# A change to a kernel

A Trainium2 kernel in raw Bass. Each change is traced through the code before it is run; then its result is given, and at the end why.

## The inputs

From the reference program:

~~~python
kernel_name = 'mk_decoder_preln_d1_seqx_r2_4d025f'
~~~

The reference program's inputs, by name, type and shape:

~~~text
x: float32 [32, 224, 512]
ctx_1024: float32 [32, 750, 512]
L0_attn_Wq: float32 [512, 512]
L0_attn_Wk: float32 [512, 512]
L0_attn_Wv: float32 [512, 512]
L0_attn_Wff: float32 [512, 512]
L0_attn_bff: float32 [512]
L0_xattn_Wk: float32 [512, 512]
L0_xattn_Wv: float32 [512, 512]
L0_xattn_bv: float32 [512]
L0_xattn_Wq: float32 [512, 512]
L0_xattn_bq: float32 [512]
L0_xattn_Wo: float32 [512, 512]
L0_xattn_bo: float32 [512]
L0_ffn_q_proj_w: float32 [128, 512]
L0_ffn_router_w: float32 [48, 128]
L0_ffn_aux_keys: float32 [2048, 128]
L0_ffn_aux_values: float32 [2048, 512]
L0_ffn_reliability_mask: float32 [2048]
L0_ffn_unc_w1: float32 [128, 512]
L0_ffn_unc_b1: float32 [128]
L0_ffn_unc_w2: float32 [1, 128]
L0_ffn_unc_b2: float32 [1]
L0_ffn_gate_w1: float32 []
L0_ffn_gate_bias: float32 []
~~~

## The kernel

This version passes the check below. Parts that the changes do not touch are left out, as marked.

~~~python
from contextlib import ExitStack
import concourse.bass as bass
from concourse import mybir
F32 = mybir.dt.float32
F32R = mybir.dt.float32r
I32 = mybir.dt.int32
U32 = mybir.dt.uint32
ALL = slice(None)
ALU = mybir.AluOpType
ACT = mybir.ActivationFunctionType
AX_X = mybir.AxisListType.X
AX_XY = mybir.AxisListType.XY
P = 128
B, S, D = 32, 224, 512
C = D // P
T, R = 2, S // 2
H = 16
DH = D // H
HB = P // DH
NB = H // HB
SK = 750
KC = 6
KP = SK // KC
HK = SK // 2
N, K8, RD = 2048, 8, 48
# ... lines 26 to 33 stand in the diff
BANK = 512
EPS = 1e-5
# ... lines 36 to 86 stand in the diff
         ("W", "keys", 1),)
SETUP = {1: (("W", "keys", 2),),
         2: (("W", "keys", 3),),
         3: (("W", "router", 0), ("W", "route", 0), ("W", "m2", 0),),
# ... lines 91 to 95 left out
FILL = {}
JOBS = {"A": 0, "X": 0, "F": 0}
for _s, _step, _arg in ORDER:
    if (_s, _step) in FILLS:
# ... lines 100 to 106 stand in the diff
    stack = ExitStack()
    with stack:
        def sb(name, shape, dt=F32):
            return stack.enter_context(nc.sbuf_tensor(name, shape, dt))
# ... lines 111 to 118 left out
        wff_at = (nc.sbuf_base + 31) // 32 * 32
        wffT = (sb("wff_hi", [P, C, D], F32R), sb("wff_lo", [P, C, D], F32R))
        over_wff = nc.alloc_sbuf_tensor_at("over_wff", [P, 2 * C, D], F32, offset=wff_at)
        m1 = sb("m1", [P, C * D])
# ... lines 123 to 129 stand in the diff
        bvc, bqc, gb = (sb(n, [P, C]) for n in ("bvc", "bqc", "gb"))
        b1c, w2c = sb("b1c", [P, 1]), sb("w2c", [P, 1])
        b2c, gwc, gbc = (sb(n, [R, 1]) for n in ("b2c", "gwc", "gbc"))
        spread = sb("spread", [P, S])
# ... lines 134 to 143 left out
        rsum = sb("rsum", [R, NB, T, HB])
        pa = sb("pa", [R, T, HB, S])
        paT = sb("paT", [R, T, HB, S])
        oT = (sb("oT_hi", [P, C, S], F32R), nc.alloc_sbuf_tensor_at("oT_lo", [P, C, S], F32R, offset=centered_at))
        big = sb("big", [P, C * SK])
        cxT = big[:, :].rearrange("p (c k) -> p c k", c=C)
        x1 = sb("x1", [R, T, D])
# ... lines 151 to 164 left out
        xa = nc.alloc_sbuf_tensor_at("xa", [R, T, D], F32, offset=pT_at)
        pxT = pT[0:KP, :, :]
        xnfT = pT[:, 0:C, :]
        xmax = sb("xmax", [R, T])
# ... lines 169 to 175 stand in the diff
        ntop = sb("ntop", [R, T])
        idx = sb("idx", [R, T, K8], U32)
        wt = sb("wt", [R, T, K8])
        wsum = sb("wsum", [R, T])
        vg = sb("vg", [R, SLOTS, KG, D])
# ... lines 181 to 188 left out
        gate = sb("gate", [R, B * T])
# ... lines 190 to 192 left out
        psA = stack.enter_context(nc.psum_tensor("psA", [P, BANKS["A"], BANK], F32))
# ... lines 194 to 196 left out
        banks, jobs = BANKS, JOBS
        full = {s: [sem(f"{s}_full{k}") for k in range(n)] for s, n in banks.items()}
        drained = {s: [sem(f"{s}_drained{k}") for k in range(n)] for s, n in banks.items()}
# ... lines 200 to 204 left out
        setup_full, setup_drained = sem("setup_full"), sem("setup_drained")
        const_step, const_ready = sem("const_step"), sem("const_ready")
        small_step, setup_hi, keys_split = sem("small_step"), sem("setup_hi"), sem("keys_split")
        waited = sem("waited")
        x_loaded, xt_loaded, xr_loaded, ctx_loaded, cxT_loaded = (sem(f"{n}_loaded") for n in ("x", "xt", "xr", "ctx", "cxT"))
        moments_stored, moments_spread, cb_stored = sem("moments_stored"), sem("moments_spread"), sem("cb_stored")
        xt_scaled, xT_split, xr_biased = sem("xt_scaled"), sem("xT_split"), sem("xr_biased")
# ... lines 212 to 214 left out
        sc_searched, top_ready, top_exped = sem("sc_searched"), sem("top_ready"), sem("top_exped")
        gathered = [sem(f"gathered{k}") for k in range(SLOTS)]
        summed, agg_stored = sem("summed"), sem("agg_stored")
        xT_hi, qk_hi, rq_hi, uT_hi, oT_hi = (sem(f"{n}_hi") for n in ("xT", "qk", "rq", "uT", "oT"))
        m2_hi, wff_hi, wff_split = sem("m2_hi"), sem("wff_hi"), sem("wff_split")
        small_loaded, mask_loaded = sem("small_loaded"), sem("mask_loaded")
# ... lines 221 to 224 left out
        def wait(eng, s, value):
            if not (isinstance(value, int) and value <= 0):
                eng.wait_ge(s, value)
        def apart(eng):
            eng.sem_inc(waited, 1)
        def bank(s, j):
            return ps[s][:, j % banks[s], :]
# ... lines 232 to 238 left out
        def wait_free(eng, s, j, b):
            wait(eng, drained[s][j % banks[s]], nth(s, j, b))
        def wait_full(eng, s, j, b):
            wait(eng, full[s][j % banks[s]], nth(s, j, b) + 1)
        def wait_drained(eng, s, j, b):
            wait(eng, drained[s][j % banks[s]], nth(s, j, b) + 1)
# ... lines 245 to 271 left out
        def row(t, b):
            return t[b, :, :] if isinstance(b, int) else t[bass.ds(b, 1), :, :].rearrange("a s d -> (a s) d")
# ... lines 274 to 281 left out
        def columns(a, b):
            return a[:, T * b:T * b + T] if isinstance(b, int) else a[:, bass.ds(T * b, T)]
        def weight(a):
            return a[:, 0:C * D].rearrange("p (c d) -> p c d", c=C)
# ... lines 286 to 292 stand in the diff
        over_d = gT[:, 1, 0:P]
        bv_rows = xnxT[:, :, 0:R]
        m1v = weight(m1)
        CENTERED = 3
        KEYED, ROUTED = CENTERED + 4, CENTERED + 5
        WEIGHED, BIASED = ROUTED + 4, ROUTED + 5
        FOLDED, FILLED = BIASED + 4, BIASED + 5
# ... lines 300 to 307 left out
        late += [va[:, :, :, :].rearrange("p t h d -> p t (h d)")] + [over_wff[0:R, T * n:T * n + T, :] for n in range(4)]
# ... lines 309 to 314 left out
        GATED = (slice(0, T * (B - 1)), slice(T * (B - 1), T * B))
# ... lines 316 to 322 left out
        def _(sp):
# ... lines 324 to 326 left out
            def load_ctx(b):
                src = row(ctx, b).rearrange("(p j) d -> p j d", j=KC)
                for part in (slice(0, R), slice(R, KP)):
# ... lines 330 to 336 left out
                sp.wait_ge(split, 2 * C)
                sp.dma_start(xwv, rows(x_wv)).then_inc(wv_loaded, 16)
                sp.dma_start(xwk, rows(x_wk)).then_inc(wk_loaded, 16)
# ... lines 340 to 348 stand in the diff
                sp.wait_ge(setup_drained, BIASED)
                sp.dma_start(big[:, :], row(ctx_t, 0)).then_inc(cxT_loaded, 16)
                sp.dma_start(cb_dram, cb[0:1, :]).then_inc(cb_stored, 16)
            def first_ctx(*_):
                sp.wait_ge(setup_drained, FILLED)
                load_ctx(0)
            def next_cxT(b, t):
                if t == 0 or (isinstance(b, int) and b == B - 1):
                    return
                wait_full(sp, "X", FILL["X", "score", 1] + 1, b)
                sp.dma_start(big[:, :], row(ctx_t, b + 1)).then_inc(cxT_loaded, 16)
            def next_ctx(b, part):
                if part == 0 or (isinstance(b, int) and b == B - 1):
                    return
                wait_full(sp, "X", FILL["X", "mix", 1], b)
                if not (isinstance(b, int) and b + 3 >= B):
                    load_x(b + 3)
                load_ctx(b + 1)
            def store_moments(b, _):
                sp.wait_ge(steps["N"], N_STEPS * (b + 1))
                sp.dma_start(row(moments_dram, b), rstd["N"][:, :]).then_inc(moments_stored, 16)
                if isinstance(b, int) and b < 2:
                    load_x(b + 1)
            def spread_moments(b, _):
                sp.wait_ge(moments_stored, 16 * (b + 1))
                wait(sp, xt_scaled, b)
                sp.dma_start(spread[:, :], row(moments_dram, b).rearrange("r t -> (r t)").partition_broadcast(P))\
                    .then_inc(moments_spread, 16)
            def next_xt(b, _):
# ... lines 378 to 387 stand in the diff
                    return
                wait_drained(sp, "X", FILL["X", "out", T - 1], b - 1)
                sp.dma_start(x1[:, :, :], tiles(row(x, b))).then_inc(xr_loaded, 16)
# ... lines 391 to 394 left out
            def store_base(b, _):
                if isinstance(b, int) and b >= WHOLE:
# ... lines 397 to 399 left out
            def store_agg(b, c):
                if c % PARTS == PARTS - 1 and not (isinstance(b, int) and b >= DIRECT):
# ... lines 402 to 404 left out
            def load_agg(_, n):
# ... lines 406 to 408 left out
                elif k < 8:
                    wait_full(sp, "A", FILL["A", "qk", NB - 1], B - 1)
                elif k < 12:
                    wait_full(sp, "A", FILL["A", "value", 0] + 2 * T - 1, B - 1)
# ... lines 413 to 419 stand in the diff
                    wait_full(sp, "X", FILL["X", "score", 1] + 1, B - 1)
                elif k < 24:
                    wait_full(sp, "X", FILL["X", "mix", 1], B - 1)
# ... lines 423 to 426 left out
            pipeline(sp, {("Z", "load"): load_agg, ("Z", "scale"): store_whole, ("W", "split"): after_split, ("W", "keys"): after_keys,
                          ("W", "cb"): first_cxT, ("W", "gb"): first_ctx,
                          ("X", "score"): next_cxT, ("X", "mix"): next_ctx, ("N", "norm"): store_moments,
                          ("N", "spread"): spread_moments, ("N", "center"): next_xt, ("X", "enter"): entered, ("R", "load"): next_xr,
                          ("F", "norm"): store_base,
                          ("G", "sum"): store_agg})
# ... lines 433 to 436 left out
        def _(pool):
            nc.gpsimd.memset(ident[:, :], 0.0).then_inc(const_step, 1)
            pool.wait_ge(const_step, 1)
            nc.gpsimd.affine_select(out=ident[:, :], in_=ident[:, :], compare_op=ALU.not_equal, fill=1.0,
                                    base=0, pattern=[[-1, P]], channel_multiplier=1).then_inc(const_ready, 1)
            nc.gpsimd.memset(over_d, 1.0 / D).then_inc(const_ready, 1)
# ... lines 443 to 450 stand in the diff
                pool.dma_start(x1[:, :, :], over_rows(attn_bff), accum_op=ALU.add).then_inc(xr_biased, 16)
            def bias_x1(b, _):
                if isinstance(b, int) and b == 0:
# ... lines 454 to 456 left out
                pool.dma_start(x1[:, :, :], over_rows(cb_dram.rearrange("a d -> (a d)")), accum_op=ALU.add).then_inc(x1_biased, 16)
            def add_base(b, _):
                pool.wait_ge(x2_normed, b + 1)
                dst = x2
                if isinstance(b, int) and b >= WHOLE:
                    dst = base[b]
                    wait_full(pool, "A", FILL["A", "mix", NB - 1], B - 1)
                nc.gpsimd.tensor_tensor(dst[:, :, :], x2[:, :, :], xnf[:, :, :], ALU.add).then_inc(base_ready, 1)
# ... lines 465 to 481 left out
            def add_scaled(_, n):
# ... lines 483 to 487 left out
                pool.dma_start(tiles(row(out, n)), late_tile[n], accum_op=ALU.add).then_inc(late_stored[k], 16)
# ... lines 489 to 492 left out
        def _(act):
# ... lines 494 to 498 left out
            act.dma_start(rwT[:, 0:RD], router_w_t).then_inc(look_up_loaded, 16)
            act.dma_start(rwT[:, LO:RS], router_w_t).then_inc(look_up_loaded, 16)
# ... lines 501 to 512 left out
            act.dma_start(x1[:, :, :], tiles(row(x, 0))).then_inc(xr_loaded, 16)
            def copy_out(s, j, b, dst, src):
                wait_full(act, s, j, b)
                nc.scalar.copy(dst, src).then_inc(drained[s][j % banks[s]], 1)
            def chunks(s, j):
                return bank(s, j)[:, 0:2 * S].rearrange("p (c s) -> p c s", c=2)
            def moments_taken(b):
                outside = isinstance(b, int) and b >= B
                act.wait_ge(steps["N"], N_STEPS * B if outside else N_STEPS * b + 1)
            def turn(s, name, dst):
# ... lines 523 to 529 left out
            def center_hi(b, _):
                act.wait_ge(xt_scaled, b + 1)
                wait_full(act, "A", max(FILL["A", "value", 0] + 2 * T - 1, FILL["A", "qk", NB - 1]), b - 1)
                nc.scalar.copy(xT[0][:, :, :], centered[:, :, :]).then_inc(xT_hi, 1)
            def qk(b, k):
                j = FILL["A", "qk", k]
                wait_full(act, "A", j, b)
                nc.scalar.copy(qkT[0][:, k % 2, :], bank("A", j)[:, 0:2 * S]).then_inc(qk_hi, 1)
            def value(b, _):
# ... lines 539 to 543 left out
            def exp_scores(b, k):
                if k >= 1:
                    wait_full(act, "A", FILL["A", "prob", k - 1] + 2 * T - 1, b)
                for t in range(T):
                    for h in range(HB):
                        if t == 0 and h % 2 == 0:
                            act.wait_ge(a_maxed, 2 * NB * b + 2 * k + h // 2 + 1)
                        last = nc.scalar.activation(pa[:, t, h, :], psA[0:R, h, t * S:(t + 1) * S], ACT.Exp,
                                                    bias=nmax[:, k % 2, h, t:t + 1], accum_out=rsum[:, k, t, h:h + 1])
                        if t == T - 1:
                            last.then_inc(drained["A"][h], 1)
# ... lines 555 to 562 left out
            def mixed(b, k):
                j = FILL["A", "mix", k]
                wait_full(act, "A", j, b)
                nc.scalar.copy(oT[0][:, k, :], bank("A", j)[:, 0:S]).then_inc(oT_hi, 1)
            def query(b, _):
                for j in range(2):
                    job = FILL["X", "query", 0] + j
                    wait_full(act, "X", job, b)
                    if isinstance(b, int) and b == 0:
                        act.wait_ge(setup_drained, FILLED)
# ... lines 573 to 576 left out
                    last.then_inc(drained["X"][job % banks["X"]], 1)
            def x_exp(b, t):
# ... lines 579 to 581 left out
                for j in range(2):
                    job = FILL["X", "score", t] + j
                    nc.scalar.activation(px[:, t, j * HK:(j + 1) * HK], bank("X", job)[0:R, 0:HK], ACT.Exp,
                                         bias=xmax[:, t:t + 1], accum_out=xsum[:, t, j:j + 1])\
                        .then_inc(drained["X"][job % banks["X"]], 1)
            def x_probs_turned(b, t):
                if t == 0:
                    moments_taken(b + 2)
                j = FILL["X", "prob", t]
                copy_out("X", j, b, pxT[:, 0:3, t * R:(t + 1) * R],
                         bank("X", j)[0:KP, 0:3 * R].rearrange("p (j q) -> p j q", j=3))
            def x_mixed(b, part):
                j = FILL["X", "mix", part]
                wait_full(act, "X", j, b)
                nc.scalar.copy(uT[0][:, 2 * part:2 * part + 2, :], chunks("X", j)).then_inc(uT_hi, 1)
            def route(b, _):
                j = FILL["F", "route", 0]
                wait(act, sc_searched, T * b)
# ... lines 600 to 607 stand in the diff
                if half == 0:
                    wait(act, sc_searched, T * b + t)
                for n in (2 * half, 2 * half + 1):
                    j = FILL["F", "score", part] + n % 2
                    copy_out("F", j, b, sc[0:R, n * BANK:(n + 1) * BANK], bank("F", j)[0:R, :])
            def f_top(b, t):
                act.wait_ge(top_ready, T * b + t + 1)
                wait(act, summed, CHUNKS * (b - 1) + PARTS * (t + 1))
                nc.scalar.activation(wt[:, t, :], top[:, t, :], ACT.Exp, bias=ntop[:, t:t + 1],
                                     accum_out=wsum[:, t:t + 1]).then_inc(top_exped, 1)
            def split_hi(_, n):
                act.wait_ge(setup_drained, n + 1)
                for c in range(C):
                    nc.scalar.activation((wqT, wkT, wvT)[n][0][:, c, :], staged[n][:, c, :], ACT.Copy,
                                         scale=float(D) ** -0.5 if n == 0 else 1.0).then_inc(setup_hi, 1)
                if n == 2:
                    act.wait_ge(small_loaded, 16 * SMALL)
            def wff_hi_half(*_):
                act.wait_ge(wff_loaded, 16)
                act.wait_ge(keys_split, 2)
                nc.scalar.copy(wffT[0][:, :, :], wff).then_inc(wff_hi, 1)
            def m2_hi_half(_, c):
                act.wait_ge(setup_full, ROUTED + c + 1)
                nc.scalar.copy(m2[0][:, c, :], spare(ROUTED + c)).then_inc(m2_hi, 1)
            def log_var(*_):
                act.wait_ge(steps["F"], F_STEPS * B - T)
                nc.scalar.activation(var_all[:, :], var_all[:, :], ACT.Ln, bias=1.0, accum_out=lsum[:, :])\
                    .then_inc(log_done, 1)
            def logits(_, part):
                cols = gate[:, GATED[part]]
                wait_drained(act, "F", FILL["F", "learn", 0], B - 2 + part)
                nc.scalar.activation(cols, cols, ACT.Sigmoid, bias=b2c[:, 0:1]).then_inc(logit_done, 1)
                act.wait_ge(clip_ready, 2 * part + 2)
                nc.scalar.activation(cols, cols, ACT.Sigmoid, scale=gwc[:, 0:1], bias=gbc[:, 0:1]).then_inc(gate_ready, 1)
            def scale(_, n):
# ... lines 643 to 649 left out
                for t in range(T):
                    last = nc.scalar.activation(late_tile[n][:, t, :], late_tile[n][:, t, :], ACT.Copy,
                                                scale=gate[:, T * n + t:T * n + t + 1])
# ... lines 653 to 661 left out
        def _(dve):
# ... lines 663 to 669 left out
            def statistics(s, b, src, rstd):
# ... lines 671 to 684 left out
                mark(s, nc.vector.tensor_scalar(rstd.bitcast(I32), ve[s][:, :].bitcast(I32), -0.5, RSQRT_SEED,
                                                ALU.mult, ALU.add))
                for _ in range(3):
# ... lines 688 to 692 left out
                    mark(s, nc.vector.scalar_tensor_tensor(rstd, tmp[s][:, :], 1.5, rstd, ALU.add, ALU.mult))
                settle(s, b)
            def norm(s, b, src, dst, normed):
# ... lines 696 to 699 left out
                last.then_inc(normed, 1)
            def x_moments(b, _):
                dve.wait_ge(x_loaded, 16 * T * (b + 1))
                statistics("N", b, xa, rstd["N"][:, :])
# ... lines 704 to 710 stand in the diff
                for t in range(T):
                    wait_drained(dve, "X", FILL["X", "out", t], b)
                if isinstance(b, int) and b == B - 1:
                    wait_full(dve, "X", FILL["X", "prob", 1] + 1, b)
                else:
                    wait_full(dve, "X", FILL["X", "turn", 0] + 1, b + 1)
                wait(dve, base_ready, b)
                norm("F", b, x2, xnf, x2_normed)
# ... lines 719 to 728 left out
                mark("F", nc.vector.tensor_copy(columns(var_all, b), mv["F"][:, :, 1]))
            def lo(dst, src, hi):
                return nc.vector.tensor_tensor(dst, src, hi.bitcast(F32), ALU.subtract)
# ... lines 732 to 736 left out
            def center_lo(b, _):
                scaled_x(b)
                dve.wait_ge(xT_hi, b + 1)
                lo(xT[1][:, :, :], centered[:, :, :], xT[0][:, :, :]).then_inc(xT_split, 1)
            def qk(b, k):
                j = FILL["A", "qk", k]
                dve.wait_ge(qk_hi, NB * b + k + 1)
                lo(qkT[1][:, k % 2, :], bank("A", j)[:, 0:2 * S], qkT[0][:, k % 2, :]).then_inc(drained["A"][j % banks["A"]], 1)
# ... lines 745 to 751 left out
            def share(b, k):
                if k == 0:
                    count["A"] = 0
                for t in range(T):
                    if t < T - 1:
                        dve.wait_ge(a_exped, NB * b + k + 1)
                    else:
                        for h in range(HB):
                            wait_drained(dve, "A", head_job(k, h), b)
                    mark("A", nc.vector.reciprocal(rsum[:, k, t, :], rsum[:, k, t, :]))
                    settle("A", b)
                    nc.vector.tensor_tensor(pa[:, t, :, :], pa[:, t, :, :],
# ... lines 764 to 776 stand in the diff
                nc.vector.tensor_reduce(xmax[:, t:t + 1], psX[0:R, :, 0:HK], AX_XY, ALU.max, negate=True).then_inc(x_maxed, 1)
            def x_probs_turned(b, t):
                j = FILL["X", "prob", t] + 1
                wait_full(dve, "X", j, b)
                nc.vector.tensor_copy(pxT[:, 3:6, t * R:(t + 1) * R], bank("X", j)[0:KP, 0:3 * R].rearrange("p (j q) -> p j q", j=3))\
                    .then_inc(drained["X"][j % banks["X"]], 1)
            def o_lo(b, k):
                j = FILL["A", "mix", k]
                dve.wait_ge(xT_split, B if isinstance(b, int) and b == B - 1 else b + 2)
                dve.wait_ge(oT_hi, NB * b + k + 1)
                lo(oT[1][:, k, :], bank("A", j)[:, 0:S], oT[0][:, k, :]).then_inc(drained["A"][j % banks["A"]], 1)
            def u_lo(b, part):
                j = FILL["X", "mix", part]
                dve.wait_ge(uT_hi, 2 * b + part + 1)
                lo(uT[1][:, 2 * part:2 * part + 2, :], bank("X", j)[:, 0:2 * S].rearrange("p (c s) -> p c s", c=2),
                   uT[0][:, 2 * part:2 * part + 2, :]).then_inc(drained["X"][j % banks["X"]], 1)
            def x_out(b, t):
                if t == 0:
                    mark("X", nc.vector.tensor_tensor(xrec[:, :], xsum[:, :, 0], xsum[:, :, 1], ALU.add))
# ... lines 796 to 798 left out
                    assert count["X"] == X_STEPS
                    dve.wait_ge(x1_biased, 16 * (b + 1))
                    if isinstance(b, int) and b == B - 1:
# ... lines 802 to 805 left out
                wait_full(dve, "X", j, b)
                nc.vector.scalar_tensor_tensor(x2[:, t, :], bank("X", j)[0:R, :], xrec[:, t:t + 1], x1[:, t, :],
                                               ALU.mult, ALU.add).then_inc(drained["X"][j % banks["X"]], 1)
# ... lines 809 to 815 stand in the diff
                nc.vector.tensor_copy(columns(gate, b), bank("F", j)[0:R, 0:T]).then_inc(drained["F"][j % banks["F"]], 1)
            def f_top(b, t):
                for n in range(2):
                    wait_drained(dve, "F", FILL["F", "score", 2 * t + 1] + n, b)
                apart(dve)
                mark("F", nc.vector.max(top[:, t, :], sc[0:R, :]))
                settle("F", b)
                nc.vector.tensor_scalar(ntop[:, t:t + 1], top[:, t, 0:1], -1.0, None, ALU.mult).then_inc(top_ready, 1)
                nc.vector.max_index(idx[:, t, :], top[:, t, :], sc[0:R, :]).then_inc(sc_searched, 1)
                assert t == 0 or count["F"] == F_STEPS
            def g_sum(b, c):
                t, part = divmod(c, PARTS)
                if c == 0:
                    count["G"] = 0
                if part == 0:
                    dve.wait_ge(top_exped, T * b + t + 1)
                    mark("G", nc.vector.reciprocal(wsum[:, t:t + 1], wsum[:, t:t + 1]))
                    settle("G", b)
                    mark("G", nc.vector.tensor_scalar(wt[:, t, :], wt[:, t, :], wsum[:, t:t + 1], None, ALU.mult))
                    settle("G", b)
                    if isinstance(b, int) and b >= DIRECT:
                        wait_full(dve, "A", FILL["A", "mix", NB - 1], B - 1)
# ... lines 838 to 841 left out
                dve.wait_ge(gathered[c % SLOTS], 16 * KG * (CHUNKS // SLOTS * b + c // SLOTS + 1))
                dst = late_tile[b][:, t, :] if isinstance(b, int) and b >= DIRECT else agg[:, :]
                for k in range(KG):
# ... lines 845 to 847 left out
                    else:
                        last = nc.vector.scalar_tensor_tensor(dst, vg[:, c % SLOTS, k, :], w, dst, ALU.mult, ALU.add)
# ... lines 850 to 853 left out
                assert c < CHUNKS - 1 or count["G"] == G_STEPS
            made = [0]
            def made_next():
                dve.wait_ge(setup_full, made[0] + 1)
                made[0] += 1
                return spare(made[0] - 1)
            def split_lo(_, n):
                w = (wqT, wkT, wvT)[n]
                nc.vector.tensor_tensor(staged[n], staged[n], made_next().unsqueeze(1).to_broadcast([P, C, D]), ALU.subtract)\
                    .then_inc(setup_drained, 1)
                dve.wait_ge(setup_drained, n + 1)
# ... lines 865 to 867 left out
                                                   float(D) ** -0.5 if n == 0 else 1.0, w[0][:, c, :].bitcast(F32),
                                                   ALU.mult, ALU.subtract).then_inc(split, 1)
                if n == 2:
# ... lines 871 to 884 stand in the diff
                nc.vector.tensor_copy(routeT[:, :, LO:RS], src).then_inc(setup_drained, 1)
            def made_m2(_, c):
                dve.wait_ge(m2_hi, c + 1)
                lo(m2[1][:, c, :], made_next(), m2[0][:, c, :]).then_inc(setup_drained, 1)
            def wff_lo_half(*_):
                dve.wait_ge(wff_hi, 1)
                lo(wffT[1][:, :, :], wff, wffT[0][:, :, :]).then_inc(wff_split, 1)
            def made_cb(*_):
                nc.vector.tensor_tensor(cb[:, :], made_next()[0:R, :], cb[:, :], ALU.add).then_inc(setup_drained, 1)
            def made_m1(_, c):
                nc.vector.tensor_scalar(m1v[:, c, :], made_next(), float(D) ** -0.5, None, ALU.mult).then_inc(setup_drained, 1)
            def made_gb(*_):
                nc.vector.tensor_scalar(gb[:, :], made_next()[:, 0:C], float(D) ** -0.5, None, ALU.mult)\
                    .then_inc(setup_drained, 1)
                assert made[0] == FILLED
# ... lines 900 to 902 left out
            def gates(_, part):
                if part == 0:
                    dve.wait_ge(mean_full, 1)
                    nc.vector.tensor_scalar(rmean[:, :], bank("A", 0)[0:R, 0:1], 1.0 / (B * S), 1e-6, ALU.mult, ALU.add)\
# ... lines 907 to 913 left out
                cols = gate[:, GATED[part]]
# ... lines 915 to 918 left out
                nc.vector.tensor_scalar(cols, cols, 0.0, 5.0, ALU.max, ALU.min).then_inc(clip_ready, 1)
            def merge(_, n):
# ... lines 921 to 925 left out
                for t in range(T):
                    last = nc.vector.scalar_tensor_tensor(late_tile[n][:, t, :], late_tile[n][:, t, :], gate[:, T * n + t:T * n + t + 1],
# ... lines 928 to 941 left out
        def _(pe):
# ... lines 943 to 946 left out
            def product3(dst, pairs):
                return product(dst, [p for s, m in pairs for p in ((s[0], m[0]), (s[0], m[1]), (s[1], m[0]))])
# ... lines 949 to 951 left out
            def filled(s, j, last):
                last.then_inc(full[s][j % banks[s]], 1)
            def both(parts, *at):
                return tuple(part[at] for part in parts)
            def turn(s, name, src, ready):
# ... lines 957 to 969 left out
            def qk(b, k):
# ... lines 971 to 980 left out
            def value(b, _):
# ... lines 982 to 984 left out
                for t in range(T):
                    for half in range(2):
                        j, cols = FILL["A", "value", 0] + 2 * t + half, slice(half * D // 2, (half + 1) * D // 2)
# ... lines 988 to 991 left out
            def scores(b, k):
                wait_drained(pe, "A", FILL["A", "qk", k], b)
                for h in range(HB):
                    wait_free(pe, "A", head_job(k, h), b)
                for t in range(T):
                    for n, (q, key) in enumerate(((0, 0), (0, 1), (1, 0))):
                        for h in range(HB):
# ... lines 999 to 1002 left out
                            if t == T - 1 and n == 2:
                                filled("A", head_job(k, h), last)
            def probs(b, k):
                for t in range(T):
                    pe.wait_ge(a_shared, T * (NB * b + k) + t + 1)
                    for c in range(T):
                        j = FILL["A", "prob", k] + T * t + c
                        wait_free(pe, "A", j, b)
                        for h in range(HB):
                            last = turned(bank("A", j)[0:R, h * R:(h + 1) * R], pa[:, t, h, c * R:(c + 1) * R])
                        filled("A", j, last)
            def mixed(b, k):
                j = FILL["A", "mix", k]
                wait_drained(pe, "A", FILL["A", "prob", k] + 2 * T - 1, b)
                wait_free(pe, "A", j, b)
                for c in range(T):
                    for h in range(HB):
# ... lines 1020 to 1035 stand in the diff
                    job = FILL["X", "query", 0] + j
                    wait_free(pe, "X", job, b)
                    for k in range(2):
                        i = 2 * j + k
                        last = product(bank("X", job)[:, k * S:(k + 1) * S],
                                       [(m1v[:, c, i * P:(i + 1) * P], xnxT[:, c, :]) for c in range(C)])
                    filled("X", job, last)
            def x_scores(b, t):
                if t == 0:
                    pe.wait_ge(cxT_loaded, 16 * (b + 1))
                    for j in range(2):
                        wait_drained(pe, "X", FILL["X", "query", 0] + j, b)
                for j in range(2):
                    job = FILL["X", "score", t] + j
                    wait_free(pe, "X", job, b)
                    filled("X", job, product(bank("X", job)[0:R, 0:HK],
                                             [(gT[:, c, t * R:(t + 1) * R], cxT[:, c, j * HK:(j + 1) * HK]) for c in range(C)]))
            def x_probs(b, t):
                for j in range(2):
                    wait_drained(pe, "X", FILL["X", "score", t] + j, b)
# ... lines 1056 to 1062 left out
            def x_mix(b, part):
                if part == 0:
                    pe.wait_ge(ctx_loaded, 16 * 2 * (b + 1))
                    for j in range(2):
                        wait_drained(pe, "X", FILL["X", "prob", 1] + j, b)
# ... lines 1068 to 1074 left out
            def x_out(b, t):
                if t == 0:
                    wait_drained(pe, "X", FILL["X", "mix", 1], b)
# ... lines 1078 to 1081 left out
            def route(b, _):
                wait_drained(pe, "F", FILL["F", "turn", 0] + 1, b)
                j = FILL["F", "route", 0]
                wait_free(pe, "F", j, b)
                product(bank("F", j)[0:RS, 0:S], [(routeT[:, c, :], xnfT[:, c, :]) for c in range(C)])
                filled("F", j, product(bank("F", j)[:, S:2 * S], [(unc1T[:, c, :], xnfT[:, c, :]) for c in range(C)]))
            def learn(b, _):
                wait_drained(pe, "F", FILL["F", "route", 0], b)
                j = FILL["F", "learn", 0]
                wait_free(pe, "F", j, b)
                for t in range(T):
                    last = product(bank("F", j)[0:R, t:t + 1], [(h1[:, t * R:(t + 1) * R], w2c[:, :])])
                filled("F", j, last)
            def f_scores(b, part):
                if isinstance(b, int) and b == 0 and part == 0:
                    pe.wait_ge(keys_split, 2)
                t, half = divmod(part, 2)
                tile = slice(t * R, (t + 1) * R)
                for n in (2 * half, 2 * half + 1):
                    j = FILL["F", "score", part] + n % 2
# ... lines 1102 to 1108 stand in the diff
                fills[0] += 1
                return spare(fills[0] - 1)
            def mean_weight(_, n):
                if n == 0:
                    pe.wait_ge(const_ready, 2)
                pe.wait_ge(weight_loaded[n], 16)
                product(place(), [(over_d, staged[n][:, c, :]) for c in range(C)]).then_inc(setup_full, 1)
            def router_key(_, n):
                if n == 0:
                    pe.wait_ge(const_ready, 3)
                    pe.wait_ge(keys_loaded, 16)
                    pe.wait_ge(look_up_loaded, 16 * LOOK_UPS)
                product(place()[0:RS, :], [(rwT, keysT[:, n * BANK:(n + 1) * BANK])]).then_inc(setup_full, 1)
            def router_columns(*_):
                dst = place()
                for i in range(C):
                    last = product(dst[:, i * RD:(i + 1) * RD], [(qw[:, i * P:(i + 1) * P], rwT[:, 0:RD])])
# ... lines 1126 to 1144 left out
            def log_mean(*_):
                pe.wait_ge(lsum_spread, 1)
                wait_free(pe, "A", 0, B)
                product(bank("A", 0)[0:R, 0:1], [(lsums, one[:, :])]).then_inc(mean_full, 1)
            pe.wait_ge(const_ready, 1)
# ... lines 1150 to 1186 left out
~~~

## The check

Each version is built for the chip and then run in the instruction-level simulator with its race detector on. The run must end, and the outputs must be finite and agree with the reference within bounds. A version can fail by a data race, a semaphore race, a deadlock, NaN or inf, wrong values, a read of memory that it has not written, or a refusal by the build. The simulator fills memory that was never written with NaN and refuses most reads of bytes that still belong to an earlier tile.

## Change 1, to the kernel above

~~~diff
--- before.py
+++ after.py
@@ -26,8 +26,7 @@
 BOT = 128
 LO = 64
 RS = LO + RD
-RK = RS + 1
-KG = 2
+KG = 1
 SLOTS = 2
 PARTS = K8 // KG
 CHUNKS = T * PARTS
@@ -36,51 +35,56 @@
 RSQRT_SEED = 1597463007.0
 BANKS = {"A": 4, "X": 2, "F": 2}
 ORDER = (
-    ("A", "qk", 0), ("A", "qk", 1), ("A", "score", 0), ("G", "sum", 0), ("A", "share", 0), ("X", "enter", 0),
-    ("X", "norm", 0), ("A", "value", 0), ("G", "sum", 1), ("A", "qk", 2), ("X", "turn", 0), ("A", "prob", 0),
-    ("F", "norm", 0), ("X", "query", 0), ("A", "score", 1), ("N", "norm", 0), ("F", "turn", 0), ("X", "score", 0),
-    ("N", "spread", 0), ("G", "sum", 2), ("G", "sum", 3), ("A", "qk", 3), ("A", "share", 1), ("X", "score", 1),
-    ("N", "center", 0), ("F", "route", 0), ("A", "mix", 0), ("X", "prob", 0), ("A", "prob", 1), ("F", "learn", 0),
-    ("X", "prob", 1), ("G", "sum", 4), ("F", "score", 0), ("A", "mix", 1), ("F", "score", 1), ("G", "sum", 5),
-    ("A", "score", 2), ("F", "top", 0), ("A", "share", 2), ("G", "sum", 6), ("X", "mix", 0), ("X", "mix", 1),
-    ("A", "prob", 2), ("F", "score", 2), ("A", "score", 3), ("X", "out", 0), ("A", "share", 3), ("X", "out", 1),
-    ("A", "mix", 2), ("A", "prob", 3), ("R", "load", 0), ("G", "sum", 7), ("F", "score", 3), ("F", "top", 1),
-    ("A", "mix", 3), ("R", "bias", 0),
+    ("A", "qk", 0), ("A", "qk", 1), ("X", "enter", 0), ("A", "score", 0), ("G", "sum", 0), ("A", "share", 0),
+    ("X", "enter", 1), ("G", "sum", 1), ("X", "norm", 0), ("A", "value", 0), ("G", "sum", 2), ("A", "qk", 2),
+    ("X", "turn", 0), ("A", "prob", 0), ("F", "norm", 0), ("X", "query", 0), ("G", "sum", 3), ("A", "score", 1),
+    ("N", "norm", 0), ("F", "turn", 0), ("X", "score", 0), ("N", "spread", 0), ("G", "sum", 4), ("G", "sum", 5),
+    ("G", "sum", 6), ("A", "qk", 3), ("A", "share", 1), ("X", "score", 1), ("N", "center", 0), ("F", "route", 0),
+    ("G", "sum", 7), ("A", "mix", 0), ("X", "prob", 0), ("A", "prob", 1), ("F", "learn", 0), ("X", "prob", 1),
+    ("G", "sum", 8), ("F", "score", 0), ("G", "sum", 9), ("A", "mix", 1), ("F", "score", 1), ("G", "sum", 10),
+    ("A", "score", 2), ("G", "sum", 11), ("F", "top", 0), ("A", "share", 2), ("G", "sum", 12), ("X", "mix", 0),
+    ("X", "mix", 1), ("A", "prob", 2), ("F", "score", 2), ("A", "score", 3), ("G", "sum", 13), ("X", "out", 0),
+    ("A", "share", 3), ("X", "out", 1), ("A", "mix", 2), ("A", "prob", 3), ("R", "load", 0), ("G", "sum", 14),
+    ("F", "score", 3), ("F", "top", 1), ("G", "sum", 15), ("A", "mix", 3), ("R", "bias", 0),
 )
 LAST = (
-    ("Z", "load", 14, 31), ("X", "enter", 0, 31), ("G", "sum", 0, 29), ("Z", "load", 11, 31), ("X", "norm", 0, 31),
-    ("X", "turn", 0, 31), ("G", "sum", 1, 29), ("Z", "load", 16, 31), ("Z", "load", 10, 31), ("X", "query", 0, 31),
-    ("F", "norm", 0, 30), ("G", "sum", 2, 29), ("F", "turn", 0, 30), ("G", "sum", 3, 29), ("Z", "load", 17, 31),
+    ("Z", "load", 14, 31), ("X", "enter", 0, 31), ("X", "enter", 1, 31), ("G", "sum", 0, 29), ("G", "sum", 1, 29),
+    ("Z", "load", 11, 31), ("X", "norm", 0, 31), ("X", "turn", 0, 31), ("G", "sum", 2, 29), ("G", "sum", 3, 29),
+    ("Z", "load", 16, 31), ("Z", "load", 10, 31), ("X", "query", 0, 31), ("F", "norm", 0, 30), ("G", "sum", 4, 29),
+    ("G", "sum", 5, 29), ("F", "turn", 0, 30), ("G", "sum", 6, 29), ("G", "sum", 7, 29), ("Z", "load", 17, 31),
     ("X", "score", 0, 31), ("Z", "load", 6, 31), ("F", "route", 0, 30), ("Z", "load", 2, 31), ("Z", "load", 3, 31),
-    ("Z", "load", 0, 31), ("G", "sum", 4, 29), ("X", "score", 1, 31), ("F", "learn", 0, 30), ("Z", "load", 9, 31),
-    ("G", "sum", 5, 29), ("F", "score", 0, 30), ("Z", "load", 4, 31), ("X", "prob", 0, 31), ("F", "score", 1, 30),
-    ("X", "prob", 1, 31), ("G", "sum", 6, 29), ("Z", "load", 7, 31), ("F", "top", 0, 30), ("F", "score", 2, 30),
-    ("X", "mix", 0, 31), ("G", "sum", 7, 29), ("Z", "load", 8, 31), ("Z", "load", 1, 31), ("X", "mix", 1, 31),
-    ("Z", "load", 18, 31), ("F", "score", 3, 30), ("Z", "load", 12, 31), ("F", "top", 1, 30), ("Z", "load", 15, 31),
-    ("G", "sum", 0, 30), ("X", "out", 0, 31), ("X", "out", 1, 31), ("G", "sum", 1, 30), ("F", "norm", 0, 31),
-    ("Z", "load", 5, 31), ("Z", "log", 0, 31), ("Z", "gate", 0, 31), ("Z", "load", 13, 31), ("G", "sum", 2, 30),
-    ("Z", "scale", 0, 31), ("Z", "scale", 1, 31), ("G", "sum", 3, 30), ("Z", "scale", 2, 31), ("F", "turn", 0, 31),
-    ("F", "route", 0, 31), ("G", "sum", 4, 30), ("Z", "load", 25, 31), ("Z", "scale", 3, 31), ("Z", "scale", 4, 31),
-    ("Z", "scale", 5, 31), ("F", "learn", 0, 31), ("G", "sum", 5, 30), ("Z", "scale", 6, 31), ("Z", "gate", 1, 31),
+    ("Z", "load", 0, 31), ("G", "sum", 8, 29), ("G", "sum", 9, 29), ("X", "score", 1, 31), ("F", "learn", 0, 30),
+    ("Z", "load", 9, 31), ("G", "sum", 10, 29), ("G", "sum", 11, 29), ("F", "score", 0, 30), ("Z", "load", 4, 31),
+    ("X", "prob", 0, 31), ("F", "score", 1, 30), ("X", "prob", 1, 31), ("G", "sum", 12, 29), ("G", "sum", 13, 29),
+    ("Z", "load", 7, 31), ("F", "top", 0, 30), ("F", "score", 2, 30), ("X", "mix", 0, 31), ("G", "sum", 14, 29),
+    ("G", "sum", 15, 29), ("Z", "load", 8, 31), ("Z", "load", 1, 31), ("X", "mix", 1, 31), ("Z", "load", 18, 31),
+    ("F", "score", 3, 30), ("Z", "load", 12, 31), ("F", "top", 1, 30), ("Z", "load", 15, 31), ("G", "sum", 0, 30),
+    ("G", "sum", 1, 30), ("X", "out", 0, 31), ("X", "out", 1, 31), ("G", "sum", 2, 30), ("G", "sum", 3, 30),
+    ("F", "norm", 0, 31), ("Z", "load", 5, 31), ("Z", "log", 0, 31), ("Z", "gate", 0, 31), ("Z", "load", 13, 31),
+    ("G", "sum", 4, 30), ("G", "sum", 5, 30), ("Z", "scale", 0, 31), ("Z", "scale", 1, 31), ("G", "sum", 6, 30),
+    ("G", "sum", 7, 30), ("Z", "scale", 2, 31), ("F", "turn", 0, 31), ("F", "route", 0, 31), ("G", "sum", 8, 30),
+    ("G", "sum", 9, 30), ("Z", "load", 25, 31), ("Z", "scale", 3, 31), ("Z", "scale", 4, 31), ("Z", "scale", 5, 31),
+    ("F", "learn", 0, 31), ("G", "sum", 10, 30), ("G", "sum", 11, 30), ("Z", "scale", 6, 31), ("Z", "gate", 1, 31),
     ("F", "score", 0, 31), ("F", "score", 1, 31), ("F", "top", 0, 31), ("Z", "load", 28, 31), ("Z", "scale", 7, 31),
-    ("Z", "load", 19, 31), ("Z", "scale", 8, 31), ("Z", "load", 27, 31), ("G", "sum", 6, 30), ("Z", "load", 21, 31),
-    ("Z", "load", 23, 31), ("F", "score", 2, 31), ("Z", "scale", 9, 31), ("Z", "load", 22, 31),
-    ("Z", "scale", 10, 31), ("G", "sum", 7, 30), ("F", "score", 3, 31), ("F", "top", 1, 31), ("Z", "scale", 11, 31),
-    ("Z", "load", 20, 31), ("Z", "scale", 12, 31), ("Z", "scale", 13, 31), ("Z", "scale", 14, 31),
-    ("G", "sum", 0, 31), ("G", "sum", 1, 31), ("Z", "scale", 15, 31), ("G", "sum", 2, 31), ("Z", "scale", 16, 31),
-    ("G", "sum", 3, 31), ("G", "sum", 4, 31), ("Z", "scale", 17, 31), ("Z", "scale", 18, 31),
-    ("Z", "scale", 19, 31), ("G", "sum", 5, 31), ("Z", "scale", 20, 31), ("Z", "load", 24, 31),
+    ("Z", "load", 19, 31), ("Z", "scale", 8, 31), ("Z", "load", 27, 31), ("G", "sum", 12, 30), ("G", "sum", 13, 30),
+    ("Z", "load", 21, 31), ("Z", "load", 23, 31), ("F", "score", 2, 31), ("Z", "scale", 9, 31), ("Z", "load", 22, 31),
+    ("Z", "scale", 10, 31), ("G", "sum", 14, 30), ("G", "sum", 15, 30), ("F", "score", 3, 31), ("F", "top", 1, 31),
+    ("Z", "scale", 11, 31), ("Z", "load", 20, 31), ("Z", "scale", 12, 31), ("Z", "scale", 13, 31),
+    ("Z", "scale", 14, 31), ("G", "sum", 0, 31), ("G", "sum", 1, 31), ("G", "sum", 2, 31), ("G", "sum", 3, 31),
+    ("Z", "scale", 15, 31), ("G", "sum", 4, 31), ("G", "sum", 5, 31), ("Z", "scale", 16, 31), ("G", "sum", 6, 31),
+    ("G", "sum", 7, 31), ("G", "sum", 8, 31), ("G", "sum", 9, 31), ("Z", "scale", 17, 31), ("Z", "scale", 18, 31),
+    ("Z", "scale", 19, 31), ("G", "sum", 10, 31), ("G", "sum", 11, 31), ("Z", "scale", 20, 31), ("Z", "load", 24, 31),
     ("Z", "scale", 21, 31), ("Z", "scale", 22, 31), ("Z", "scale", 23, 31), ("Z", "scale", 24, 31),
-    ("G", "sum", 6, 31), ("Z", "load", 26, 31), ("Z", "scale", 25, 31), ("Z", "scale", 26, 31),
-    ("Z", "scale", 27, 31), ("Z", "scale", 28, 31), ("Z", "scale", 29, 31), ("G", "sum", 7, 31),
-    ("Z", "scale", 30, 31), ("Z", "scale", 31, 31),
+    ("G", "sum", 12, 31), ("G", "sum", 13, 31), ("Z", "load", 26, 31), ("Z", "scale", 25, 31), ("Z", "scale", 26, 31),
+    ("Z", "scale", 27, 31), ("Z", "scale", 28, 31), ("Z", "scale", 29, 31), ("G", "sum", 14, 31),
+    ("G", "sum", 15, 31), ("Z", "scale", 30, 31), ("Z", "scale", 31, 31),
 )
 FILLS = {("A", "qk"): 1, ("A", "value"): 2 * T, ("A", "score"): HB, ("A", "prob"): 2 * T,
          ("A", "mix"): 1,
-         ("X", "enter"): 2, ("X", "turn"): 2, ("X", "query"): 2, ("X", "score"): 2, ("X", "prob"): 2,
+         ("X", "enter"): 1, ("X", "turn"): 2, ("X", "query"): 2, ("X", "score"): 2, ("X", "prob"): 2,
          ("X", "mix"): 1, ("X", "out"): 1,
          ("F", "turn"): 2, ("F", "route"): 1, ("F", "learn"): 1, ("F", "score"): 2}
-EXTRA_PREC = ((("N", "norm", 0), ("F", "turn", 0)), (("N", "norm", 0), ("X", "prob", 0)), (("X", "enter", 0), ("N", "center", 0)),
+EXTRA_PREC = ((("N", "norm", 0), ("F", "turn", 0)), (("N", "norm", 0), ("X", "prob", 0)), (("X", "enter", 1), ("N", "center", 0)),
               (("N", "center", 0), ("A", "mix", 0)))
 FIRST = (("N", "norm", 0), ("N", "spread", 0), ("W", "mean", 0), ("N", "center", 0), ("W", "split", 0),
          ("W", "mean", 1), ("W", "mean", 2), ("W", "split", 1), ("W", "split", 2), ("W", "keys", 0),
@@ -100,7 +104,7 @@
         FILL[_s, _step, _arg] = JOBS[_s]
         JOBS[_s] += FILLS[_s, _step]
 assert all(JOBS[_s] % BANKS[_s] == 0 for _s in JOBS)
-N_STEPS, A_STEPS, X_STEPS, F_STEPS, G_STEPS = 13, 8, 15, 18, 12
+N_STEPS, A_STEPS, X_STEPS, F_STEPS, G_STEPS = 13, 8, 15, 18, 4
 def build(nc, x, ctx, attn_wq_t, attn_wk_t, attn_wv_t, attn_wff_t, attn_bff, x_wk, x_wv, x_bv, x_wq, x_bq,
           x_wo_t, x_bo, q_proj_w, router_w_t, aux_keys_t, aux_values, mask, unc_w1_t, unc_b1, unc_w2,
           unc_b2, gate_w1, gate_bias, ctx_t, x_t, out):
@@ -123,7 +127,8 @@
         m2_at = (nc.sbuf_base + 31) // 32 * 32
         m2 = (sb("m2_hi", [P, C, D], F32R), sb("m2_lo", [P, C, D], F32R))
         over_m2 = nc.alloc_sbuf_tensor_at("over_m2", [P, 2 * C, D], F32, offset=m2_at)
-        rk = sb("rk", [RK, N], F32R)
+        rkS = sb("rkS", [RS, N], F32R)
+        rkL = sb("rkL", [RS, N], F32R)
         routeT = sb("routeT", [P, C, RS])
         unc1T = sb("unc1T", [P, C, BOT])
         ident = sb("ident", [P, P])
@@ -169,7 +174,7 @@
         xsum = sb("xsum", [R, T, 2])
         xrec = sb("xrec", [R, T])
         x2 = sb("x2", [R, T, D])
-        rq = (sb("rq_hi", [RK, S], F32R), sb("rq_lo", [RK, S], F32R))
+        rqS = sb("rqS", [RS, S], F32R)
         sc = sb("sc", [P, N])
         h1 = sc[0:BOT, 0:S]
         top = sb("top", [R, T, K8])
@@ -286,7 +291,7 @@
         xwk, xwv, xwq, woT = (weight(a) for a in (cx, m1, sc, big))
         staged = [weight(cx), weight(m1), over_m2[:, 0:C, :]]
         wff = over_wff[:, C:2 * C, :]
-        rk32 = over_wff[0:RK, 0:C, :].rearrange("p c d -> p (c d)")
+        rk32 = over_wff[0:RS, 0:C, :].rearrange("p c d -> p (c d)")
         keysT = sc[:, :]
         qw = cx[:, C * D:(C + 1) * D]
         rwT = gT[:, 0, 0:RS]
@@ -340,9 +345,7 @@
             def after_keys(_, n):
                 if n == 3:
                     sp.wait_ge(setup_drained, KEYED)
-                    for row_of_mask in (RD, RS):
-                        sp.dma_start(rk32[row_of_mask:row_of_mask + 1, :], mask.rearrange("(a n) -> a n", a=1))\
-                            .then_inc(mask_loaded, 16)
+                    sp.dma_start(rk32[RD:RD + 1, :], mask.rearrange("(a n) -> a n", a=1)).then_inc(mask_loaded, 16)
                     sp.dma_start(xwq, rows(x_wq)).then_inc(wq_loaded, 16)
                     sp.dma_start(wff, rows(attn_wff_t)).then_inc(wff_loaded, 16)
             def first_cxT(*_):
@@ -378,10 +381,10 @@
                 if isinstance(b, int) and b == 0:
                     sp.wait_ge(xT_split, 1)
                     sp.dma_start(flat(centered), row(x_t, 1)).then_inc(xt_loaded, 16)
-            def entered(b, _):
-                if isinstance(b, int) and b + 2 >= B:
+            def entered(b, t):
+                if t < T - 1 or (isinstance(b, int) and b + 2 >= B):
                     return
-                wait_full(sp, "X", FILL["X", "enter", 0] + 1, b)
+                wait_full(sp, "X", FILL["X", "enter", t], b)
                 sp.dma_start(flat(centered), row(x_t, b + 2)).then_inc(xt_loaded, 16)
             def next_xr(b, _):
                 if isinstance(b, int) and b == 0:
@@ -413,7 +416,7 @@
                 elif k < 13:
                     wait_full(sp, "A", FILL["A", "mix", NB - 1], B - 1)
                 elif k < 17:
-                    wait_drained(sp, "X", FILL["X", "enter", 0] + 1, B - 1)
+                    wait_drained(sp, "X", FILL["X", "enter", 1], B - 1)
                 elif k < 19:
                     wait_full(sp, "X", FILL["X", "query", 0] + 1, B - 1)
                 elif k < 21:
@@ -443,8 +446,8 @@
             nc.gpsimd.memset(one[:, :], 1.0)
             nc.gpsimd.memset(rwT[:, RD:LO], 0.0)
             nc.gpsimd.memset(routeT[:, :, RD:LO], 0.0)
-            nc.gpsimd.memset(rq[1][:, :].bitcast(F32), 0.0)
-            nc.gpsimd.memset(rq[0][:, :].bitcast(F32), 1.0).then_inc(const_ready, 1)
+            nc.gpsimd.memset(rkL[:, :].bitcast(F32), 0.0)
+            nc.gpsimd.memset(rqS[:, :].bitcast(F32), 1.0).then_inc(const_ready, 1)
             def bias_x(b, _):
                 pool.wait_ge(xr_loaded, 16 * (b + 1))
                 apart(pool)
@@ -600,8 +603,8 @@
                 if isinstance(b, int) and b == 0:
                     act.wait_ge(const_ready, 3)
                 wait_full(act, "F", j, b)
-                nc.scalar.copy(rq[0][0:RD, :], bank("F", j)[0:RD, 0:S])
-                nc.scalar.copy(rq[0][LO:RS, :], bank("F", j)[LO:RS, 0:S])
+                nc.scalar.copy(rqS[0:RD, :], bank("F", j)[0:RD, 0:S])
+                nc.scalar.copy(rqS[LO:RS, :], bank("F", j)[LO:RS, 0:S])
                 nc.scalar.activation(h1, bank("F", j)[:, S:2 * S], ACT.Gelu, bias=b1c[:, 0:1]).then_inc(rq_hi, 1)
             def f_score(b, part):
                 t, half = divmod(part, 2)
@@ -704,7 +707,7 @@
                 assert count["N"] == N_STEPS
             def x_norm(b, _):
                 for t in range(T):
-                    wait_drained(dve, "X", FILL["X", "enter", 0] + t, b)
+                    wait_drained(dve, "X", FILL["X", "enter", t], b)
                 wait_full(dve, "X", FILL["X", "prob", 1] + 1, b - 1)
                 norm("X", b, x1, xnx, x1_normed)
             def f_norm(b, _):
@@ -764,13 +767,13 @@
                                             rsum[:, k, t, :].unsqueeze(2).to_broadcast([R, HB, S]),
                                             ALU.mult).then_inc(a_shared, 1)
                 assert k < NB - 1 or count["A"] == A_STEPS
-            def x_enter(b, _):
-                dve.wait_ge(xr_biased, 16 * (b + 1))
-                for t in range(T):
-                    j = FILL["X", "enter", 0] + t
-                    wait_full(dve, "X", j, b)
-                    nc.vector.tensor_tensor(x1[:, t, :], bank("X", j)[0:R, :], x1[:, t, :], ALU.add)\
-                        .then_inc(drained["X"][j % banks["X"]], 1)
+            def x_enter(b, t):
+                if t == 0:
+                    dve.wait_ge(xr_biased, 16 * (b + 1))
+                j = FILL["X", "enter", t]
+                wait_full(dve, "X", j, b)
+                nc.vector.tensor_tensor(x1[:, t, :], bank("X", j)[0:R, :], x1[:, t, :], ALU.add)\
+                    .then_inc(drained["X"][j % banks["X"]], 1)
             def x_maxima(b, t):
                 for j in range(2):
                     wait_full(dve, "X", FILL["X", "score", t] + j, b)
@@ -809,7 +812,7 @@
             def route(b, _):
                 j = FILL["F", "route", 0]
                 dve.wait_ge(rq_hi, b + 1)
-                lo(rq[1][0:RD, :], bank("F", j)[0:RD, 0:S], rq[0][0:RD, :]).then_inc(drained["F"][j % banks["F"]], 1)
+                lo(rqS[LO:RS, :], bank("F", j)[LO:RS, 0:S], rqS[LO:RS, :]).then_inc(drained["F"][j % banks["F"]], 1)
             def learn(b, _):
                 j = FILL["F", "learn", 0]
                 wait_full(dve, "F", j, b)
@@ -871,14 +874,15 @@
                     dve.wait_ge(small_loaded, 16 * SMALL)
                     nc.vector.tensor_copy(bv_rows, bvc[:, :].unsqueeze(2).to_broadcast([P, C, R])).then_inc(small_step, 1)
             def router_key(_, n):
-                nc.vector.tensor_scalar(rk32[0:RS, n * BANK:(n + 1) * BANK], made_next()[0:RS, :],
+                nc.vector.tensor_scalar(rk32[:, n * BANK:(n + 1) * BANK], made_next()[0:RS, :],
                                         float(RD) ** -0.5, None, ALU.mult).then_inc(setup_drained, 1)
             def router_split(*_):
-                dve.wait_ge(mask_loaded, 32)
+                dve.wait_ge(mask_loaded, 16)
                 dve.wait_ge(setup_drained, KEYED)
-                nc.vector.tensor_copy(rk[:, :], rk32).then_inc(keys_split, 1)
+                dve.wait_ge(const_ready, 3)
+                nc.vector.tensor_copy(rkS[:, :], rk32).then_inc(keys_split, 1)
                 dve.wait_ge(keys_split, 1)
-                lo(rk[LO:RK, :], rk32[LO:RK, :], rk[LO:RK, :]).then_inc(keys_split, 1)
+                lo(rkL[0:RD + 1, :], rk32[0:RD + 1, :], rkS[0:RD + 1, :]).then_inc(keys_split, 1)
             def router_columns(*_):
                 src = made_next()[:, 0:C * RD].rearrange("p (c r) -> p c r", c=C)
                 nc.vector.tensor_copy(routeT[:, :, 0:RD], src)
@@ -1020,16 +1024,16 @@
                         last = nc.tensor.matmul(bank("A", j)[h * DH:(h + 1) * DH, 0:S], va[:, c, HB * k + h, :],
                                                 paT[:, c, h, :], start=c == 0, stop=c == T - 1)
                 filled("A", j, last)
-            def enter(b, _):
-                if isinstance(b, int) and b == 0:
-                    pe.wait_ge(wff_split, 1)
-                    pe.wait_ge(setup_drained, FILLED)
-                wait_drained(pe, "A", FILL["A", "mix", NB - 1], b)
-                for t in range(T):
-                    j = FILL["X", "enter", 0] + t
-                    wait_free(pe, "X", j, b)
-                    filled("X", j, product3(bank("X", j)[0:R, :], [(both(oT, ALL, c, slice(t * R, (t + 1) * R)), both(wffT, ALL, c, ALL))
-                                                                   for c in range(C)]))
+            def enter(b, t):
+                if t == 0:
+                    if isinstance(b, int) and b == 0:
+                        pe.wait_ge(wff_split, 1)
+                        pe.wait_ge(setup_drained, FILLED)
+                    wait_drained(pe, "A", FILL["A", "mix", NB - 1], b)
+                j = FILL["X", "enter", t]
+                wait_free(pe, "X", j, b)
+                filled("X", j, product3(bank("X", j)[0:R, :], [(both(oT, ALL, c, slice(t * R, (t + 1) * R)), both(wffT, ALL, c, ALL))
+                                                               for c in range(C)]))
             def query(b, _):
                 wait_drained(pe, "X", FILL["X", "turn", 0] + 1, b)
                 for j in range(2):
@@ -1102,7 +1106,7 @@
                     cols = slice(n * BANK, (n + 1) * BANK)
                     wait_free(pe, "F", j, b)
                     filled("F", j, product(bank("F", j)[0:R, :],
-                                           [(rq[0][:, tile], rk[:, cols]), (rq[1][:, tile], rk[:, cols])]))
+                                           [(rqS[:, tile], rkS[:, cols]), (rqS[:, tile], rkL[:, cols])]))
             fills = [0]
             def place():
                 wait(pe, setup_drained, fills[0] - 3)
~~~

### Trace

1. The diff, in its order.
- Constants: `RK` goes and `KG` is 1, so `PARTS` is 8, `CHUNKS` 16, and `vg` halves.
- `ORDER` and `LAST`: "G" has 16 sums and `("X","enter")` has args 0 and 1. `FILLS` gives enter 1 fill each, and `EXTRA_PREC` names enter 1.
- `G_STEPS` goes from 12 to 4.
- `rk` [113,N] becomes `rkS` and `rkL` [112,N]; the `rq` pair becomes `rqS`; `rk32` has 112 rows.
- `after_keys`: one mask DMA instead of two. `entered` and `load_agg` use `FILL["X","enter",1]`.
- Pool memsets now clear `rkL` and fill `rqS` with ones.
- ACT `route` writes `rqS`; DVE `route` takes the low part in place at rows 64 to 111.
- `x_enter` and PE `enter` are split by t, and `x_norm` uses `FILL["X", "enter", t]`.
- `router_split`: `mask_loaded` 16, a new `const_ready` wait, and writes of `rkS` and `rkL`. `f_scores` multiplies `rqS` by each.

2. Job numbers. X per iteration is 1+1+2+2+4+4+2+2 = 18, a multiple of 2, as before. Enter 0 is job 0 and enter 1 is job 1, since no other X entry stands between them. The banks are 0 and 1 as before, so the bank order of every later X job is kept.

3. Does the early `enter` stall PE or DVE? PE waits `wait_drained(pe, "A", FILL["A", "mix", NB - 1], b)`. That comes from `o_lo`, whose `("A","mix",3)` stands near the end of the preceding iteration. DVE waits `xr_biased` 16*(b+1); that comes from `("R","bias")` at the end of the preceding iteration, fed by `drained` of X out. Neither needs a later step of the same iteration, by the printed lines. Some of Pool's lines are left out.

4. Is `centered` reloaded too early? `oT_lo` shares its bytes. `entered` returns for t=0 and at t=1 waits `full` of job 1. TensorE matmuls complete in program order, as the Trainium skill's TensorE page states, so job 0's reads are done as well. `x_norm` waits for both drains before reading `x1`. This closes.

5. Score algebra. `rk32` rows 0 to 47 hold k, row 48 the mask, rows 49 to 63 zero (`rwT[:, RD:LO]` is cleared), and rows 64 to 111 k again. `rkS` is its rounding. `rkL` has rows 0 to 48 as remainders and zeros below. `rqS` has q_hi, ones in rows 48 to 63, and q_lo in rows 64 to 111. The sum is q_hi·k_hi + mask_hi + q_lo·k_hi + q_hi·k_lo + mask_lo, the same terms as before. The old mask remainder at row 112 now sits in `rkL` row 48. The values agree.

6. Who writes these before PE reads? The `rkL` memset precedes the `rqS` memset that increments `const_ready` to 3. Each Q7 core takes its instructions in order, and both memsets cover rows 0 to 111. DVE waits `const_ready` 3 before `lo(rkL...)`, and PE waits `keys_split` 2. The mask row has its single DMA at 16, and DVE waits 16. `wff_hi_half` overwrites the `rk32` bytes only after `keys_split` 2. Closed.

7. In-place `lo(rqS[LO:RS], bank[LO:RS], rqS[LO:RS])`: one PSUM input, one SBUF input, both starting at partition 64. `rq_hi` comes on the third ACT instruction, after both copies. PE `learn` waits `drained` of route before the scores. The next overwrite of `rqS` by ACT waits `sc_searched` T*b, which follows the drained scores. Legal and ordered.

8. Space: `rkS` + `rkL` add 8192 bytes, `rqS` saves 896, `vg` goes from 8192 to 4096. The net is +3200 bytes per partition. The total cannot be formed from the printed lines.

9. G counts. Two marks per t (the reciprocal and the scaling) give 4. The former 12 was 4 plus one inner mark in each of 8 chunks; with `KG` 1 there is no inner one. `gathered[c % SLOTS]` at b=0: c=0 waits 16, c=2 waits 32, c=15 waits 16*8=128 on slot 1. For b=1, c=0 waits 16*9. These agree with one gather per chunk. The gather's own lines are left out.

10. Order of G against F. `LAST` runs F 30 beside G 29, so in one iteration F stands at b and G at b-1. DVE `f_top(b, t)` writes `idx[:, t, :]` by `max_index`, and the gathers of b-1 take their rows from `idx`, which is one [R,T,K8] buffer. Does every gather of half t finish before that write? For t=0, chunks 0 to 7 must be done: sums 0 to 11 stand before `("F","top",0)`, and each waits for its gather. Closed for t=0.

11. For t=1, chunks 8 to 15 must be done. The old order was `("G","sum",7), ("F","score",3), ("F","top",1)`, with all sums of b-1 first. The new order is `("G","sum",14), ("F","score",3), ("F","top",1), ("G","sum",15)`. At `f_top(b,1)` DVE has waited for gather 14 on `gathered[0]`, and on `gathered[1]` only up to gather 13 (value 16*(8*(b-1)+7)). Gather 15 of b-1 reads `idx[:, 1, 7]`, and its completion, 16*(8*(b-1)+8), is first waited for at sum 15, after `max_index` has been issued.

12. Does something else order it? Besides its own `settle` after `max`, `f_top` on DVE waits only for the two drains of score 3, from ACT `f_score`. That in turn depends on PE, and for half 0 on `sc_searched`. None of these waits on gather 15. Gather 14's semaphore says nothing of gather 15, which is the later DMA: the skill's DMA page gives order through the DMA's completion semaphore. In `LAST` sum 15 stands before top 1, so only the `ORDER` iterations are exposed.

13. Other state crossed by this swap: ACT `f_top(b,1)` writes `wt[:, 1, :]` only after `summed` 16*(b-1)+16, which includes sum 15. So `wt` is safe. No cycle forms from it either: DVE goes on from `f_top` to sum 15 without waiting for ACT. The lasting gap is `idx`.

14. Weighing. The router split, the enter split and the semaphore counts hold. The fault that stands is `max_index` of batch b overwriting `idx[:, 1, :]` with gather 15 of batch b-1 not known to be complete. In timing the gather probably ends long before, so the values would likely be right, but nothing printed orders the two accesses. The gather's lines are left out, which leaves some doubt. The forecast is a data race on `idx`.

Verdict before the run: it fails with a data race (chance of passing: 24 in 100).

### Result

The version failed with a data race.

~~~text
RaceCondition: Single-core race (core 0)
WRITE(idx) without proper synchronization with prior op READ(idx) that updates gathered1 to 128, but this WRITE only waited on gathered1 >= 112.
Prior Instruction I-557 :  PL DMACopy out=[dt.float32@vg_set+512:[[1024, 112], [1, 512]]] in=[dt.float32@in_L0_ffn_aux_values_set:[[512, 2048], [1, 512]], dt.uint32@idx_set+15:[[16, 112], [1, 1]], R[Pool_last_index_555]] queue=qPoolDynamic mode=Copy oob_is_err=True cce_op=AluOpType.bypass single_packet=False ant_dge_precooked=False  update:S[gathered1]+=16
Current Instruction I-3689 : DVE MaxIndex out=[dt.uint32@idx_set+8:[[16, 112], [1, 8]]] in=[dt.float32@top_set+8:[[16, 112], [1, 8]], dt.float32@sc_set:[[2048, 112], [1, 2048]]]  update:S[sc_searched]++1
~~~

## Trying a fix

Step 11 found it: the prior read of `idx_set+15` is gather 15 raising `gathered1` to 128; the `MaxIndex` at `idx_set+8` waited on 112. Sum 15 supplies the missing 128, so `ORDER` must place it before top 1, as `LAST` does.

~~~diff
--- before.py
+++ after.py
@@ -46,5 +46,5 @@
     ("X", "mix", 1), ("A", "prob", 2), ("F", "score", 2), ("A", "score", 3), ("G", "sum", 13), ("X", "out", 0),
     ("A", "share", 3), ("X", "out", 1), ("A", "mix", 2), ("A", "prob", 3), ("R", "load", 0), ("G", "sum", 14),
-    ("F", "score", 3), ("F", "top", 1), ("G", "sum", 15), ("A", "mix", 3), ("R", "bias", 0),
+    ("F", "score", 3), ("G", "sum", 15), ("F", "top", 1), ("A", "mix", 3), ("R", "bias", 0),
 )
 LAST = (
~~~

DVE now waits for `gathered1` at 128 in sum 15 before `max_index` of the next batch, and sum 14 covers slot 0. No job number, count or byte changes. A cycle is unlikely, because `LAST` already runs sum 15 of batch 29 before top 1 of batch 30. The remaining risk is a second fault behind this message, chiefly in the router split or in Pool's left-out gather lines; both look sound. Chance of passing: 88 in 100.

The patched version passed the check.

The run confirms that sum 15 ahead of top 1 orders the pair, and the check found no second fault; the patched version was not run on a chip. The patch cures the fault and keeps `KG` at 1. It gives up top 1 running on DVE while gather 15 is outstanding. "`ORDER` must place it before top 1" is too strong: a wait on `gathered[1]` in `f_top` before `max_index`, for the count that sum 15 waits for, is another place to mend. For Pool's left-out gather lines, "both look sound" rested on no printed line of the kernel; the passed check speaks for them.

## Why change 1 failed

The rule is in the Trainium skill's DMA page: a DMA's completion count shows it finished only once it is full; here nothing else that DVE had waited for covered gather 15. The starting kernel had `("G", "sum", 7)`, its last sum, before `("F", "top", 1)`; that order protected `idx`, since DVE learns in `g_sum` that a gather is done.

No wait of the failing program gives a chip that order either. A late gather could fetch the row that the next batch's index names; whether timing would let that happen was not tried.

The trace in hindsight. The forecast of the trace was right. Step 11 decided it, and step 12 rightly found no other wait that orders the pair.

The result settles the doubt left in step 14 about the unseen gather lines, and the assumption of step 9: the gather does read `idx` and does update `gathered1`. Step 3 also rested partly on left-out Pool lines. The remark in step 14 that the gather "probably ends long before" is a guess and not run. The patched version differs from the failing one only in `ORDER`, so the enter split, the router split, the space and the counts of steps 2 to 9 passed the check there.

To carry over. When a change splits or reorders pipeline steps, check for each buffer that a DMA reads, such as the indices of a gather, that the instruction that overwrites it is ordered after that read, as by a wait for that DMA's full count on the overwriting engine or through a chain of waits from another; a wait for an earlier DMA on another slot's semaphore, or on an earlier count, does not by itself cover it.
